# A change to a kernel

A Trainium2 kernel in Tile for eight cores. Each change is traced through the code before it is run; then its result is given, and at the end why.

## The inputs

From the reference program:

~~~python
kernel_name = 'mk_prb_d1_jaxref_r8_2d1c0c'
~~~

The reference program's inputs, by name, type and shape, before any split over the cores:

~~~text
L0_attn_x: bfloat16 [32, 256, 128]
L0_attn_wq: bfloat16 [16, 128, 8]
L0_attn_bq: bfloat16 [16, 1, 8]
L0_attn_wk: bfloat16 [16, 128, 8]
L0_attn_bk: bfloat16 [16, 1, 8]
L0_attn_wv: bfloat16 [16, 128, 8]
L0_attn_bv: bfloat16 [16, 1, 8]
L0_attn_wo: bfloat16 [128, 128]
L0_attn_bo: bfloat16 [128]
L0_ffn_W_r: bfloat16 [128, 128]
L0_ffn_W_k: bfloat16 [128, 128]
L0_ffn_W_v: bfloat16 [128, 128]
L0_ffn_mu_r: bfloat16 [128]
L0_ffn_mu_k: bfloat16 [128]
~~~

## The kernel

This version passes the check below.

~~~python
import numpy as np
import concourse.bass as bass
from concourse import mybir
from concourse.libnrt import (
    PhysicalAddress,
    get_dma_mask_from_physical,
    logical_to_physical_core_id,
)
F32 = mybir.dt.float32
BF16 = mybir.dt.bfloat16
ACT = mybir.ActivationFunctionType
ALU = mybir.AluOpType
ENG = mybir.EngineType
B, S, C, H, E = 4, 256, 128, 16, 8
EPS = 1e-5
SCALE = 1.0 / float(np.sqrt(E))
UNIT = 3
SAFE = 80.0 * float(np.sqrt(E))
AVN = 80
AVW = H * (E + 1) + AVN - (E + 1)
def input_shard_spec():
    return {"L0_attn_x": (("core_a", "core_b", "hbm"), None, None)}
def kernel(tc, ins, outs):
    nc = tc.nc
    out = outs[0]
    V, G, A, T, SY = nc.vector, nc.gpsimd, nc.scalar, nc.tensor, nc.sync
    const = tc.alloc_tile_pool(name="const", bufs=1)
    work = tc.alloc_tile_pool(name="work", bufs=1)
    slow = tc.alloc_tile_pool(name="slow", bufs=1)
    ppool = tc.alloc_tile_pool(name="ppool", bufs=6)
    ps_s = tc.alloc_tile_pool(name="ps_s", bufs=1, space=bass.MemoryType.PSUM)
    ps_av = tc.alloc_tile_pool(name="ps_av", bufs=1, space=bass.MemoryType.PSUM)
    ps_m = tc.alloc_tile_pool(name="ps_m", bufs=1, space=bass.MemoryType.PSUM)
    def ct(shape, dt, name):
        return const.tile(shape, dt, name=name)
    x_sb = [ct([128, 2, C], BF16, f"x{b}") for b in range(B)]
    xv = ins["L0_attn_x"].rearrange("b (p j) c -> b p j c", j=2)
    w, raw, mu = {}, {}, {}
    xqv = ins["L0_attn_x"].rearrange("b (j p o) c -> b o p j c", o=2, j=2)
    def load_x(eng, b):
        if b < B - 1:
            eng.dma_start(out=x_sb[b][:], in_=xv[b])
        else:
            for o in range(2):
                for a, z in ((0, 32), (32, 48), (48, 64)):
                    eng.dma_start(out=x_sb[b][64 * o + a:64 * o + z, :, :], in_=xqv[b, o][a:z])
    def load_w(eng, n):
        w[n] = ct([128, H, E], BF16, n)
        eng.dma_start(out=w[n][:], in_=ins["L0_attn_" + n].rearrange("h d e -> d h e"))
    bkq = ct([128, 2], BF16, "bkq")
    def load_bias(eng, n):
        c = "kq".index(n[1])
        eng.dma_start(out=bkq[:, c:c + 1], in_=ins["L0_attn_" + n].rearrange("h o e -> (h e) o"))
    bvB = ct([128, H * E], BF16, "bvB")
    def load_raw(eng, n, k):
        raw[n] = ct([128, 128], BF16, "raw_" + n)
        eng.dma_start(out=raw[n][:], in_=ins[k][:, :])
    def load_mu(eng, n):
        mu[n] = ct([128, 1], BF16, "mu" + n)
        eng.dma_start(out=mu[n][:], in_=ins["L0_ffn_mu_" + n].rearrange("(c o) -> c o", o=1))
    pat = np.zeros((128, 4), np.float32)
    for p in range(128):
        pat[p, (p % 32) // 8] = 1.0
    mask = ct([128, 4], F32, "mask")
    mh = nc.inline_tensor(pat)
    boB = ct([128, 128], BF16, "boB")
    load_x(SY, 0)
    load_w(A, "wk")
    load_w(SY, "wq")
    SY.dma_start(out=mask[:], in_=mh[:, :])
    load_bias(SY, "bq")
    load_bias(SY, "bk")
    load_x(SY, 1)
    load_w(SY, "wv")
    SY.dma_start(out=bvB[:], in_=ins["L0_attn_bv"].rearrange("h o e -> o (h e)").broadcast_to([128, H * E]))
    load_raw(SY, "wo", "L0_attn_wo")
    load_raw(SY, "wr", "L0_ffn_W_r")
    load_raw(SY, "wkf", "L0_ffn_W_k")
    load_raw(SY, "wvf", "L0_ffn_W_v")
    load_mu(SY, "r")
    load_mu(SY, "k")
    SY.dma_start(out=boB[:], in_=ins["L0_attn_bo"].rearrange("(o c) -> o c", o=1).broadcast_to([128, 128]))
    load_x(SY, 2)
    load_x(SY, 3)
    ident = ct([128, 128], BF16, "ident")
    G.memset(ident[:], 0.0)
    G.affine_select(out=ident[:], in_=ident[:], compare_op=ALU.not_equal, fill=1.0,
                    base=0, pattern=[[-1, 128]], channel_multiplier=1)
    zeros = ct([128, 256], BF16, "zeros")
    V.memset(zeros[:], 0.0)
    mhalf = ct([128, 2], F32, "mhalf")
    V.memset(mhalf[:], -0.5)
    warm = ct([1, 2], F32, "warm")
    ones = ct([1, 2], F32, "ones")
    V.memset(ones[:], 1.0)
    eps = ct([128, 1], F32, "eps")
    V.memset(eps[:], EPS)
    blk = ct([128, H], BF16, "blk")
    G.memset(blk[:], 1.0)
    G.affine_select(out=blk[:], in_=blk[:], compare_op=ALU.is_ge, fill=0.0,
                    base=0, pattern=[[-E, H]], channel_multiplier=1)
    G.affine_select(out=blk[:], in_=blk[:], compare_op=ALU.is_ge, fill=0.0,
                    base=E - 1, pattern=[[E, H]], channel_multiplier=-1)
    one = ct([128, 1], BF16, "one")
    V.memset(one[:], 1.0)
    e_col = ct([128, 1], F32, "e_col")
    V.memset(e_col[:], float(np.exp(SCALE)))
    xnT = [ct([128, 2, 130], BF16, f"xnT{b}") for b in range(B)]
    vflat = [ct([128, H * (E + 1) + AVW], BF16, f"vaug{b}") for b in range(B)]
    vaug = [t[:, 0:2 * H * (E + 1)].rearrange("p (t h e) -> p t h e", t=2, e=E + 1) for t in vflat]
    for b in range(B):
        V.memset(xnT[b][:, 1, 0:2], 0.0)
        V.memset(vaug[b][:, :, :, E:E + 1], 1.0)
        V.memset(vflat[b][:, 2 * H * (E + 1):], 0.0)
    def cur(b, j):
        return xnT[b][:, j, 2:130]
    xpT = ct([128, 2, 128], BF16, "xpT")
    G.memset(xpT[:, 0, 0:1], 0.0)
    def last_prev():
        x = both(B - 1)
        G.tensor_copy(out=xpT[:, :, 64:128], in_=x[:, :, 0:64])
        G.tensor_copy(out=xpT[:, :, 1:64], in_=x[:, :, 64:127])
        G.tensor_copy(out=xpT[:, 1, 0:1], in_=x[:, 0, 127:128])
    def prev(b, j):
        if b == B - 1:
            return xpT[:, j, :]
        return xnT[b][:, 0, 2:130] if j else xnT[b][:, 1, 1:129]
    def both(b):
        return xnT[b][:, :, 2:130]
    def misc(shape, dt=F32):
        return ps_m.tile(shape, dt, name="misc", tag="misc")
    bkm = ct([128, 1], F32, "bkm")
    xns, mvs, rstds, sts = {}, {}, {}, {}
    def ln_stats(b, j):
        if b not in sts:
            sts[b] = work.tile([128, 2, 6], F32, name=f"st{b}")
        V.bn_stats(out=sts[b][:, j, :], in_=x_sb[b][:, j, :])
    def ln_rstd(b):
        mvs[b] = work.tile([128, 2, 2], F32, name=f"mv{b}")
        rstds[b] = work.tile([128, 2], F32, name=f"rstd{b}")
        if b == 0:
            std = [work.tile([128, 1], F32, name=f"std{j}") for j in range(2)]
            for j in range(2):
                V.bn_aggr(out=mvs[b][:, j, :], in_=sts[b][:, j, :])
                A.activation(std[j][:], mvs[b][:, j, 1:2], ACT.Sqrt, bias=eps[:])
            A.activation(warm[:], ones[:], ACT.Exp)
            for j in range(2):
                V.reciprocal(out=rstds[b][:, j:j + 1], in_=std[j][:])
            return
        for j in range(2):
            V.bn_aggr(out=mvs[b][:, j, :], in_=sts[b][:, j, :])
        ve = work.tile([128, 2], F32, name=f"ve{b}")
        V.tensor_scalar(out=ve[:], in0=mvs[b][:, :, 1], scalar1=EPS, scalar2=None, op0=ALU.add)
        G.tensor_tensor(out=rstds[b][:], in0=ve[:], in1=mhalf[:], op=ALU.pow)
    def ln_xn(b):
        xns[b] = work.tile([128, 2, C], BF16, name=f"xn{b}")
        for j in range(2):
            V.tensor_scalar(out=xns[b][:, j, :], in0=x_sb[b][:, j, :], scalar1=mvs[b][:, j, 0:1],
                            scalar2=rstds[b][:, j:j + 1], op0=ALU.subtract, op1=ALU.mult)
    def ln(b):
        for j in range(2):
            ln_stats(b, j)
        ln_rstd(b)
    def half16(ps, n):
        return ps[:, 256 * n:256 * n + 256].bitcast(BF16).rearrange("p (a c) -> p a c", a=4)
    def xT(b, extra=(), names=(), o=None):
        bank = misc([128, 512])
        xp = half16(bank, 0)
        for j in range(2):
            T.transpose(xp[:, j, :], xns[b][:, j, :], ident[:])
        for n, (ab, j) in enumerate(extra):
            T.transpose(xp[:, 2 + n, :], atts[ab][:, j, :, :].rearrange("p h e -> p (h e)"), ident[:])
        weights_mm(xp[:, 2:4, :], names)
        po = bank[:, 256:512].rearrange("p (j d) -> p j d", j=2)
        if o is not None:
            o_mm(po, o)
        V.tensor_copy(out=both(b), in_=xp[:, 0:2, :])
        if b == B - 1:
            last_prev()
        if extra:
            keep_attT(xp[:, 2:2 + len(extra), :], extra)
        weights_out(xp[:, 2:4, :], names)
        if o is not None:
            o_out(po, o)
    def keep_attT(ps, which):
        t = work.tile([128, len(which), 128], BF16, name="attT{}{}".format(*which[0]))
        V.tensor_copy(out=t[:], in_=ps)
        kept.append(t)
        for n, key in enumerate(which):
            attTs[key] = t[:, n, :]
    kqs, qT, kT, qm = {}, {}, {}, {}
    def flat(n):
        return w[n][:].rearrange("c h e -> c (h e)")
    def qk(b):
        ps = misc([128, 2, 256])
        pk, pq = ps[:, 0, :], ps[:, 1, :]
        kqs[b] = work.tile([128, 2, 256], BF16, name=f"kq{b}")
        kT[b], qT[b] = kqs[b][:, 0, :], kqs[b][:, 1, :]
        qm[b] = work.tile([128, 4, 256], BF16, name=f"qm{b}")
        if b == 0:
            pqs = [ps_banks("pq", 2)[:, 0, 0:128], ps_av.tile([128, 128], F32, name="pq1", tag="av")[:]]
            pk_all = ps_banks("pk", 1)[:, 0, 0:256]
            for j in range(2):
                at = slice(128 * j, 128 * j + 128)
                T.matmul(pk[:, at], wkm[:].rearrange("c h e -> c (h e)"), cur(b, j), start=True, stop=True)
                T.matmul(pqs[j], flat("wq"), cur(b, j), start=True, stop=True)
            A.activation(km0[:], pk, ACT.Identity, bias=bkm[:])
            for j in range(2):
                V.tensor_scalar(out=qT[b][:, 128 * j:128 * j + 128], in0=pqs[j], scalar1=bkq[:, 1:2], scalar2=None, op0=ALU.add)
            T.matmul(pk_all, flat("wk"), both(b), start=True, stop=True)
            V.tensor_scalar(out=kT[b], in0=pk_all, scalar1=bkq[:, 0:1], scalar2=None, op0=ALU.add)
        else:
            T.matmul(pk, flat("wk"), both(b), start=True, stop=True)
            T.matmul(pq, flat("wq"), both(b), start=True, stop=True)
            V.tensor_tensor(out=kqs[b][:], in0=ps[:], in1=bkq[:].rearrange("p (n o) -> p n o", o=1).broadcast_to([128, 2, 256]),
                            op=ALU.add)
    mask_b = ct([128, 4, 256], BF16, "mask_b")
    wkm, km0 = ct([128, H, E], BF16, "wkm"), ct([128, 256], BF16, "km0")
    G.memset(wkm[:], 0.0)
    G.tensor_copy(out=wkm[:].rearrange("c (g i) e -> c g i e", i=4)[:, :, 0, :],
                  in_=w["wk"][:].rearrange("c (g i) e -> c g i e", i=4)[:, :, 0, :])
    def masked(b, variants=(1, 2, 3)):
        if b:
            V.tensor_tensor(out=qm[b][:], in0=mask_b[:], in1=qT[b].rearrange("p (o s) -> p o s", o=1).broadcast_to([128, 4, 256]),
                            op=ALU.mult)
        else:
            for i in variants:
                V.tensor_scalar(out=qm[b][:, i, :], in0=qT[b], scalar1=mask[:, i:i + 1], scalar2=None, op0=ALU.mult)
    def fill(n):
        ps = misc([128, 256])
        for _ in range(n):
            T.matmul(ps[:], zeros[:, 0:128], zeros[:], start=True, stop=True)
    sq, attTs, kept, avs, pts, pend = {}, {}, [], {}, {}, []
    def squares(b):
        sq[b] = work.tile([128, 2, 256], BF16, name=f"sq{b}")
        G.tensor_tensor(out=sq[b][:], in0=kqs[b][:], in1=kqs[b][:], op=ALU.mult)
    HH = H // 2
    def shifted_attention():
        k_all, q_all = (nc.dram_tensor(n, [B, 128, 256], BF16) for n in ("k_all", "q_all"))
        v_all = nc.dram_tensor("v_all", [B, 2, 2, 128, HH * (E + 1)], BF16)
        for b in range(B):
            G.dma_start(out=q_all[b, :, :], in_=qT[b])
            G.dma_start(out=k_all[b, :, :], in_=kT[b])
            att = slow.tile([128, 2, H, E], BF16, name="satt")
            for c in range(2):
                qs = slow.tile([128, 2, 64], BF16, name="qs")
                for j in range(2):
                    G.dma_start(out=qs[:, j, :], in_=q_all[b, 64 * c:64 * c + 64, 128 * j:128 * j + 128].rearrange("c s -> s c"))
                G.dma_start(out=v_all[b, c, :, :, :].rearrange("t p f -> p t f"),
                            in_=vaug[b][:, :, HH * c:HH * c + HH, :].rearrange("p t h e -> p t (h e)"))
                kb = slow.tile([128, HH, E, 256], BF16, name="skb", tag="all")
                G.dma_start(out=kb[:].rearrange("p h e t -> p (h e t)"),
                            in_=k_all[b, 64 * c:64 * c + 64, :].rearrange("(o r) t -> o (r t)", o=1).broadcast_to([128, 64 * 256]))
                sc = slow.tile([128, 2, HH, 256], F32, name="ssc")
                for j in range(2):
                    q4 = qs[:, j, :].rearrange("p (h o e) -> p h o e", h=HH, o=1)
                    for t in range(2):
                        pr = slow.tile([128, HH, 128, E], F32, name="spr", tag="prod")
                        G.tensor_tensor(out=pr[:], in0=kb[:, :, :, 128 * t:128 * t + 128].rearrange("p h e t -> p h t e"),
                                        in1=q4.broadcast_to([128, HH, 128, E]), op=ALU.mult)
                        V.tensor_reduce(out=sc[:, j, :, 128 * t:128 * t + 128], in_=pr[:], op=ALU.add,
                                        axis=mybir.AxisListType.X)
                vb = slow.tile([128, 256, HH, E + 1], BF16, name="svb", tag="all")
                G.dma_start(out=vb[:].rearrange("p t h e -> p (t h e)"),
                            in_=v_all[b, c, :, :, :].rearrange("(o t) p f -> o (t p f)", o=1).broadcast_to([128, 256 * HH * (E + 1)]))
                for j in range(2):
                    top = slow.tile([128, HH, 1], F32, name="stop")
                    V.tensor_reduce(out=top[:, :, 0], in_=sc[:, j, :, :], op=ALU.max, axis=mybir.AxisListType.X)
                    V.tensor_tensor(out=sc[:, j, :, :], in0=sc[:, j, :, :], in1=top[:].broadcast_to([128, HH, 256]), op=ALU.subtract)
                    p = slow.tile([128, HH, 1, 256], BF16, name="sp")
                    G.tensor_tensor(out=p[:, :, 0, :], in0=e_col[:].rearrange("p (o u) -> p o u", o=1).broadcast_to([128, HH, 256]),
                                    in1=sc[:, j, :, :], op=ALU.pow)
                    pv = slow.tile([128, HH, E + 1, 256], BF16, name="spv", tag="prod")
                    G.tensor_tensor(out=pv[:], in0=p[:].broadcast_to([128, HH, E + 1, 256]),
                                    in1=vb[:].rearrange("p t h e -> p h e t"), op=ALU.mult)
                    av = slow.tile([128, HH, E + 1], F32, name="sav")
                    V.tensor_reduce(out=av[:], in_=pv[:], op=ALU.add, axis=mybir.AxisListType.X)
                    rden = slow.tile([128, HH, 1], F32, name="srden")
                    V.reciprocal(out=rden[:], in_=av[:, :, E:E + 1])
                    V.tensor_tensor(out=att[:, j, HH * c:HH * c + HH, :], in0=av[:, :, 0:E],
                                    in1=rden[:].broadcast_to([128, HH, E]), op=ALU.mult)
            to = base[b] if b in base else xbs[b]
            for c in range(2):
                wb = slow.tile([128, 64, 128], BF16, name="swb", tag="all")
                G.dma_start(out=wb[:].rearrange("p d c -> p (d c)"), in_=ins["L0_attn_wo"][64 * c:64 * c + 64, :].rearrange(
                    "(o d) c -> o (d c)", o=1).broadcast_to([128, 64 * 128]))
                for j in range(2):
                    pr = slow.tile([128, 64, 128], F32, name="swr", tag="prod")
                    G.tensor_tensor(out=pr[:], in0=wb[:], in1=att[:, j, :, :].rearrange("p (o h) e -> p o (h e)", o=1).broadcast_to(
                        [128, 64, 128]), op=ALU.mult)
                    po = slow.tile([128, 64], F32, name="spo")
                    V.tensor_reduce(out=po[:], in_=pr[:], op=ALU.add, axis=mybir.AxisListType.X)
                    V.tensor_tensor(out=to[:, j, 64 * c:64 * c + 64], in0=po[:], in1=to[:, j, 64 * c:64 * c + 64], op=ALU.add)
    def fall_back(k, sp):
        shifted_attention()
        for t in kept:
            V.memset(t[:], 0.0)
        left = {b for b in range(B) if (b, 0) not in attTs}
        for b in left:
            V.memset(qm[b][:], 0.0)
            V.memset(vaug[b][:, :, :, 0:E], 0.0)
            V.memset(atts[b][:], 0.0)
            if b in avs:
                V.memset(avs[b][:], 0.0)
                for st in range(2):
                    V.memset(avs[b][:, st, 0:H * (E + 1)].rearrange("p (h e) -> p h e", e=E + 1)[:, :, E:E + 1], 1.0)
        V.memset(sp[:], 0.0)
        for u in {id(t): t for n, bk, t in pend + [(0, 0, pts[u]) for u in range(k - 1, k + 2)]}.values():
            V.memset(u[:], 1.0)
    th = {}
    def v_mm(ps, b):
        for j in range(2):
            T.matmul(ps[:, j, :], both(b)[:, j, :], flat("wv"), start=True, stop=True)
    def v_out(ps, b):
        V.tensor_tensor(out=vaug[b][:, :, :, 0:E], in0=ps.rearrange("p j (h e) -> p j h e", e=E),
                        in1=bvB[:].rearrange("p (o h e) -> p o h e", o=1, e=E).broadcast_to([128, 2, H, E]), op=ALU.add)
    def r_mm(ps, b):
        for j in range(2):
            T.matmul(ps[:, j, :], cur(b, j), wT["wr", 0][:], start=True, stop=False)
            T.matmul(ps[:, j, :], prev(b, j), wT["wr", 1][:], start=False, stop=True)
    def gates(bs):
        ps = misc([128, 2, 2, 128])
        for n, b in enumerate(bs):
            r_mm(ps[:, n, :, :], b)
        t = work.tile([128, 2, 2, 128], BF16, name=f"th{bs[0]}")
        A.activation(t[:], ps[:], ACT.Tanh, scale=0.5)
        for n, b in enumerate(bs):
            th[b] = t[:, n, :, :]
    def k_mm(ps, b):
        for j in range(2):
            T.matmul(ps[:, j, :], wT["wkf", 0][:], cur(b, j), start=True, stop=False)
            T.matmul(ps[:, j, :], wT["wkf", 1][:], prev(b, j), start=False, stop=True)
    def k_out(ps, b):
        kr = work.tile([128, 2, 128], BF16, name=f"kr{b}")
        V.tensor_scalar(out=kr[:], in0=ps, scalar1=0.0, scalar2=None, op0=ALU.max)
        kas[b] = work.tile([128, 2, 128], BF16, name=f"ka{b}")
        G.tensor_tensor(out=kas[b][:], in0=kr[:], in1=kr[:], op=ALU.mult)
    def o_mm(ps, b):
        for j in range(2):
            T.matmul(ps[:, j, :], kas[b][:, j, :], wT["wvf"][:], start=True, stop=True)
    def o_out(ps, b):
        t1s[b] = work.tile([128, 2, 128], F32, name=f"t1{b}")
        V.scalar_tensor_tensor(out=t1s[b][:], in0=th[b], scalar=1.0, in1=ps, op0=ALU.add, op1=ALU.mult)
        if b < B - 1:
            add_base(b, G if b < B - 2 else V)
    def add_base(b, eng):
        base[b] = work.tile([128, 2, 128], F32, name=f"base{b}")
        eng.tensor_tensor(out=base[b][:], in0=t1s[b][:], in1=xbs[b][:], op=ALU.add)
    def n_mm(ps, _):
        for b in range(B):
            for c in range(4):
                T.matmul(ps.rearrange("p a (c h) -> p (a c) h", h=H)[:, 4 * b + c, :],
                         sq[b][:].rearrange("e n s -> e (n s)")[:, 128 * c:128 * c + 128], blk[:], start=True, stop=True)
    def n_out(ps, _):
        top = work.tile([128, 1], F32, name="top")
        V.tensor_reduce(out=top[:], in_=ps.rearrange("p a c -> p (a c)"), op=ALU.max, axis=mybir.AxisListType.X)
        guard["safe"] = work.tile([128, 1], BF16, name="safe")
        V.tensor_scalar(out=guard["safe"][:], in0=top[:], scalar1=SAFE, scalar2=None, op0=ALU.is_le)
    def p_mm(ps, b):
        for j in range(2):
            T.matmul(ps[:, j, :], attTs[b, j], wT["wo"][:], start=True, stop=True)
    def p_out(ps, b):
        V.tensor_tensor(out=obs[b][0][:], in0=ps, in1=base[b][:], op=ALU.add)
    kas, t1s, base, guard = {}, {}, {}, {}
    stage = {"v": (v_mm, v_out), "k": (k_mm, k_out), "o": (o_mm, o_out), "n": (n_mm, n_out), "p": (p_mm, p_out)}
    def chunk_mm(*what):
        ps = misc([128, 2, 2, 128])
        for n, (s, b) in enumerate(what):
            stage[s][0](ps[:, n, :, :], b)
        return [lambda s=s, b=b, n=n: stage[s][1](ps[:, n, :, :], b) for n, (s, b) in enumerate(what)]
    def chunk(*what):
        for f in chunk_mm(*what):
            f()
    wT = {}
    def weights_mm(ps, names):
        for c, n in enumerate(names):
            T.transpose(ps[:, c, :], raw[n][:], ident[:])
    def weights_out(ps, names):
        for c, n in enumerate(names):
            if n in ("wr", "wkf"):
                k = "r" if n == "wr" else "k"
                omu = ct([128, 1], F32, "omu" + k)
                V.tensor_scalar(out=omu[:], in0=mu[k][:], scalar1=-1.0, scalar2=1.0, op0=ALU.mult, op1=ALU.add)
                wT[n, 0] = ct([128, 128], BF16, n + "T0")
                wT[n, 1] = ct([128, 128], BF16, n + "T1")
                V.tensor_scalar(out=wT[n, 0][:], in0=ps[:, c, :], scalar1=mu[k][:], scalar2=None, op0=ALU.mult)
                V.tensor_scalar(out=wT[n, 1][:], in0=ps[:, c, :], scalar1=omu[:], scalar2=None, op0=ALU.mult)
            else:
                wT[n] = ct([128, 128], BF16, n + "T")
                V.tensor_scalar(out=wT[n][:], in0=ps[:, c, :], scalar1=0.5 if n == "wvf" else 1.0,
                                scalar2=None, op0=ALU.mult)
    def weights(*names):
        ps = misc([128, len(names), 128], BF16)
        weights_mm(ps, names)
        weights_out(ps, names)
    xbs = {}
    def xb(b):
        xbs[b] = work.tile([128, 2, 128], F32, name=f"xb{b}")
        for j in range(2):
            G.tensor_tensor(out=xbs[b][:, j, :], in0=x_sb[b][:, j, :], in1=boB[:], op=ALU.add)
    obs = [[ct([128, 2, 128], BF16, f"ob{b}")] for b in range(B - 1)]
    obs.append([ct([128, 1, 128], BF16, f"ob{B - 1}_{j}") for j in range(2)])
    atts = {}
    for b in range(B):
        atts[b] = ct([128, 2, H, E], BF16, f"att{b}")
    def place(b, h):
        g, i = h // 4, h % 4
        return i * 4 + g if b < B - 1 else i // 2 * 8 + g * 2 + i % 2
    def norm(b):
        av = avs[b][:, :, 0:H * (E + 1)].rearrange("p j (h e) -> p j h e", e=E + 1)
        rden = work.tile([128, 2, H, 1], F32, name=f"rden{b}")
        V.reciprocal(out=rden[:], in_=av[:, :, :, E:E + 1])
        for j in range(2):
            dst = atts[b][:, j, :, :].rearrange("p (g i) e -> p i g e", i=4)
            src, by = (t.rearrange("p (i g) e -> p i g e", i=4) for t in
                       (av[:, j, :, 0:E], rden[:, j, :, :].broadcast_to([128, H, E])))
            V.tensor_tensor(out=dst, in0=src, in1=by, op=ALU.mult)
    def norm_last(j, at, halves_, g0, g1, between=lambda: None, wait=False):
        m, n = len(halves_), g1 - g0
        src = at[:, 0:2 * n * m * (E + 1)].rearrange("p (a h e) -> p a h e", a=m, e=E + 1)
        rden = work.tile([128, m, 2 * n, 1], F32, name=f"rden_last{j}{halves_[0]}{g0}")
        V.reciprocal(out=rden[:], in_=src[:, :, :, E:E + 1])
        between()
        dst = atts[B - 1][:, j, :, :].rearrange("p (g a c) e -> p a g c e", a=2, c=2)
        def products():
            for k, a in enumerate(halves_):
                V.tensor_tensor(out=dst[:, a, g0:g1, :, :], in0=src[:, k, :, 0:E].rearrange("p (g c) e -> p g c e", c=2),
                                in1=rden[:, k, :, :].broadcast_to([128, 2 * n, E]).rearrange("p (g c) e -> p g c e", c=2),
                                op=ALU.mult)
        if wait:
            return products
        products()
    def attT(which, more=None, bank=None):
        bank = misc([128, 512]) if bank is None else bank
        ps = half16(bank, 0)
        ps2 = bank[:, 256:512].rearrange("p (j d) -> p j d", j=2)
        for n, (b, j) in enumerate(which):
            T.transpose(ps[:, n, :], atts[b][:, j, :, :].rearrange("p h e -> p (h e)"), ident[:])
        if more:
            stage[more[0]][0](ps2, more[1])
            stage[more[0]][1](ps2, more[1])
        keep_attT(ps[:, 0:len(which), :], which)
        return bank
    def flag(bank):
        T.matmul(bank[0:1, 128:129], guard["safe"][:], one[:], start=True, stop=True)
        guard["unsafe"] = work.tile([1, 1], mybir.dt.int32, name="flag")
        V.tensor_scalar(out=guard["unsafe"][:], in0=bank[0:1, 128:129], scalar1=127.5, scalar2=None, op0=ALU.is_lt)
    def oproj(which, ps=None):
        ps = misc([128, len(which), 2, 128]) if ps is None else ps
        for n, (b, js) in enumerate(which):
            for j in js:
                T.matmul(ps[:, n, j, :], attTs[b, j], wT["wo"][:], start=True, stop=True)
        for n, (b, js) in enumerate(which):
            dst = obs[b][0] if b < B - 1 else obs[b][js[0]]
            a, z = js[0], js[-1] + 1
            V.tensor_tensor(out=dst[:], in0=ps[:, n, a:z, :], in1=base[b][:, a:z, :], op=ALU.add)
    J = (0, 1)
    banks = [(b, (4 * g + i,), (0, 1)) for b in range(B - 1) for i in range(4) for g in range(4)]
    banks += [(B - 1, (4 * g + i, 4 * g + i + 1), (st,)) for st in range(2) for i in (0, 2) for g in range(4)]
    units = [banks[k:k + UNIT] for k in range(0, len(banks), UNIT)]
    K = len(units)
    free = UNIT * ((K - 1) % 2)
    def parts(bank):
        b, hs, sts = bank
        n = 128 * len(sts)
        return [(h, tt, (2 * c + tt) * n, n) for c, h in enumerate(hs) for tt in range(2)]
    def ps_banks(name, first, n=1):
        return ps_s.tile([128, n, 512], F32, name=name, offset=2048 * first)
    def scores(k):
        u = units[k]
        sp = ps_banks("sp", UNIT * ((k + 1) % 2), len(u))
        work_list = [[(n, bk) + p for p in parts(bk)] for n, bk in enumerate(u)]
        for r in range(max(len(x) for x in work_list)):
            for lst in work_list:
                if r < len(lst):
                    n, (b, hs, sts), h, tt, off, cols = lst[r]
                    g, i = h // 4, h % 4
                    on_k = b == 0 and i == 0
                    T.matmul(sp[:, n, off:off + cols], (km0 if on_k else kT[b])[32 * g:32 * g + 32, tt * 128:(tt + 1) * 128],
                             qT[b][32 * g:32 * g + 32, 0:256] if on_k else
                             qm[b][32 * g:32 * g + 32, i, sts[0] * 128:sts[0] * 128 + cols],
                             start=True, stop=True, tile_position=(32 * g, 0))
        return sp
    def exps(u, sp):
        pt = ppool.tile([128, UNIT, 512], BF16, name="pt", tag="pt")
        n = len(u)
        A.activation(pt[:, 0:n, :], sp[:, 0:n, :], ACT.Exp, scale=SCALE)
        return pt
    halves = {}
    def av_bank(n, bank, pt, width):
        b, hs, sts = bank
        if b not in avs:
            avs[b] = ps_av.tile([128, 2, AVW], F32, name="av", tag="av")
            if b == B - 1:
                halves[0] = [avs[b][:, 0, 0:AVW], avs[b][:, 0, 8 * (E + 1):AVW]]
        for h, tt, off, cols in parts(bank):
            if tt:
                continue
            for c, st in enumerate(sts):
                at, vat = place(b, h) * (E + 1), h * (E + 1)
                dst = avs[b][:, st, at:at + width]
                if b == B - 1:
                    at = place(b, h) % 8 * (E + 1)
                    dst = halves[st][place(b, h) // 8][:, at:at + width]
                for t in range(2):
                    o = off + t * cols + c * 128
                    T.matmul(dst, pt[:, n, o:o + 128], vflat[b][:, vat + t * H * (E + 1):vat + t * H * (E + 1) + width],
                             start=(t == 0), stop=(t == 1))
    J = (0, 1)
    def warm_av(n):
        ps = ps_av.tile([128, 256], F32, name="warm_av", tag="av")
        for _ in range(n):
            T.matmul(ps[:], zeros[:, 0:128], zeros[:], start=True, stop=True)
    late = {0: lambda: warm_av(4), 12: lambda: gates((2, 3))}
    plan = {
        0: lambda: chunk(("v", 0)),
        1: lambda: weights("wvf", "wo"),
        2: lambda: xT(1, names=("wkf",)),
        3: lambda: qk(1),
        4: lambda: chunk(("v", 1), ("k", 0)),
        5: lambda: weights("wr"),
        6: lambda: xT(2),
        7: lambda: qk(2),
        8: lambda: gates((0, 1)),
        9: lambda: chunk(("v", 2), ("k", 1)),
        10: lambda: xT(3, [(0, 0), (0, 1)], o=0),
        11: lambda: qk(3),
    }
    def full_mask():
        G.tensor_copy(out=mask_b[:], in_=mask[:].rearrange("p (i o) -> p i o", o=1).broadcast_to([128, 4, 256]))
    after = {
        0: [lambda: ln_xn(1), full_mask],
        1: [lambda: squares(0)],
        3: [lambda: masked(1), lambda: xb(0)],
        2: [lambda: ln(2)],
        4: [lambda: ln_xn(2)],
        6: [lambda: squares(1)],
        8: [lambda: masked(2), lambda: ln(3), lambda: squares(2)],
        9: [lambda: ln_xn(3), lambda: xb(1)],
        11: [lambda: masked(3), lambda: squares(3), lambda: xb(2)],
        13: [lambda: chunk(("v", 3), ("k", 2)), lambda: xb(3)],
    }
    def values(limit_batch, width):
        done = []
        while pend and pend[0][1][0] <= limit_batch:
            n, bank, pt = pend.pop(0)
            av_bank(n, bank, pt, width)
            done.append(bank)
        return done
    with tc.manual_schedule(engines={ENG.PE, ENG.Activation, ENG.DVE, ENG.Pool}):
        sp = ps_banks("warm_sp", 0)
        def keep_warm(n):
            for c in range(n):
                T.matmul(sp[:, 0, 0:256], zeros[:, 0:128], zeros[:], start=True, stop=True)
        FLAG = 15
        ahead, ahead_chunk = {8, 10, 11, 13}, {}
        keep_warm(15)
        ln(0)
        ln_xn(0)
        for j in range(2):
            tp = ps_av.tile([128, 128], BF16, name="tp", tag="av") if j else misc([128, 128], BF16)
            T.transpose(tp[:], xns[0][:, j, :], ident[:])
            V.tensor_copy(out=cur(0, j), in_=tp[:])
        keep_warm(1)
        V.tensor_tensor(out=bkm[:], in0=bkq[:, 0:1], in1=mask[:, 0:1], op=ALU.mult)
        qk(0)
        keep_warm(3)
        masked(0, (1,))
        ln(1)
        masked(0, (2, 3))
        sps = {}
        def compute(k):
            if k not in sps:
                sps[k] = scores(k)
        def av_of(u, width):
            pend.extend((n, bk, pts[u]) for n, bk in enumerate(units[u]))
            first = pend[0][1][0]
            done = values(first, width)
            return first if done[-1] == banks[16 * first + 15] else None
        for k in range(FLAG - 1):
            compute(k)
            if k in ahead_chunk:
                compute(k + 1)
            if k in plan:
                plan[k]()
            if k not in pts:
                pts[k] = exps(units[k], sps[k])
            if k in ahead:
                compute(k + 1)
            if k in late:
                late[k]()
            if k >= 2:
                b = av_of(k - 2, AVN if k < 15 else 48)
                if b is not None:
                    norm(b)
            for f in after.get(k, []):
                f()
        k = FLAG - 1
        compute(k)
        compute(k + 1)
        bank = attT([(1, 0), (1, 1)], more=("n", None))
        pts[k] = exps(units[k], sps[k])
        av_of(k - 2, 48)
        k = FLAG
        compute(k + 1)
        flag(bank)
        av_of(k - 2, 48)
        pts[k] = exps(units[k], sps[k])
        pts[k + 1] = exps(units[k + 1], sps[k + 1])
        rest = chunk_mm(("k", 3), ("o", 1))
        compute(k + 2)
        av_of(k - 1, 48)
        unsafe = nc.values_load(guard["unsafe"][0:1, 0:1], engines=[ENG.DVE, ENG.Pool])
        with tc.If(unsafe != 0, preferred_fallthrough_block=False):
            fall_back(k, sps[k + 2])
        pts[k + 2] = exps(units[k + 2], sps[k + 2])
        for f in rest:
            f()
        av_of(k, 48)
        norm(2)
        compute(k + 3)
        pts[k + 3] = exps(units[k + 3], sps[k + 3])
        chunk(("p", 0), ("o", 2))
        def last_values(u, st, width=48):
            for n, bk in enumerate(units[u]):
                if bk[2] == (st,):
                    av_bank(n, bk, pts[u], width)
        last_values(K - 6, 0)
        compute(K - 3)
        pts[K - 3] = exps(units[K - 3], sps[K - 3])
        attT([(2, 0), (2, 1)], more=("p", 1))
        last_values(K - 5, 0)
        compute(K - 2)
        pts[K - 2] = exps(units[K - 2], sps[K - 2])
        last_values(K - 4, 0)
        ob2, t13 = chunk_mm(("p", 2), ("o", 3))
        ob2()
        norm_last(0, halves[0][0], (0, 1), 0, 4, t13)
        compute(K - 1)
        pts[K - 1] = exps(units[K - 1], sps[K - 1])
        halves[1] = [ps_banks(f"av_last{a}", UNIT * (K % 2) + 1 + a)[:, 0, :] for a in range(2)]
        last_values(K - 4, 1)
        last_values(K - 3, 1)
        at = ps_av.tile([128, 512], F32, name="at", tag="av")
        norm_last(1, halves[1][0], (0,), 0, 4, lambda: add_base(B - 1, V))
        attT([(B - 1, 0)], bank=at)
        last_values(K - 2, 1, E + 1)
        end = ps_banks("av_end", free + 2)[:, 0, :]
        def end_values():
            for c, h in enumerate(units[K - 1][0][1]):
                for t in range(2):
                    o, vat = (2 * c + t) * 128, t * H * (E + 1) + h * (E + 1)
                    T.matmul(end[:, c * (E + 1):(c + 1) * (E + 1)], pts[K - 1][:, 0, o:o + 128],
                             vflat[B - 1][:, vat:vat + E + 1], start=(t == 0), stop=(t == 1))
        first = norm_last(1, halves[1][1], (1,), 0, 3, wait=True)
        end_values()
        second = norm_last(1, end, (1,), 3, 4, wait=True)
        first()
        second()
        oproj([(B - 1, (0,))], ps_banks("po_half", free)[:, :, 0:256].rearrange("p n (j d) -> p n j d", j=2))
        attT([(B - 1, 1)])
        oproj([(B - 1, (1,))], ps_banks("po_last", free + 1)[:, :, 0:256].rearrange("p n (j d) -> p n j d", j=2))
    P64 = 64
    every = [ct([128, 8, 256], BF16, f"every{n}") for n in range(B - 1)]
    every += [ct([P64, 8, 256], BF16, f"every{n}") for n in (B - 1, B)]
    ov = out.rearrange("(r b) (p j) d -> b p r (j d)", b=B, j=2)
    pieces = [(ov[b], obs[b][0][:].rearrange("p j d -> p (j d)"), [(slice(0, 128), slice(0, 256))]) for b in range(B - 1)]
    pieces += [(ov[B - 1][P64 * n:P64 * n + P64], obs[B - 1][n][:, 0, :],
                [(slice(P64 * j, P64 * j + P64), slice(128 * j, 128 * j + 128)) for j in range(2)]) for n in range(2)]
    with tc.collective(replica_groups=[list(range(8))], shared_outs=[e[:] for e in every], sems=len(pieces)) as cc:
        for arm in tc.SwitchCoreId([ENG.Pool, ENG.SP]):
            rank = arm.logical % 8
            first = arm.logical - rank
            def phys(r):
                return logical_to_physical_core_id(first + r, arm.node_id_4, trn_type="TRN2")
            if rank == 0:
                cc.wait_entry_barrier(synchronizes=[e[:] for e in every])
                total = sum(bin(get_dma_mask_from_physical(phys(r), phys(0))).count("1") for r in range(1, 8))
                for n, (dst, src, parts_) in enumerate(pieces):
                    if n < B - 1:
                        SY.dma_start(out=dst[:, 0, :], in_=src)
                    else:
                        G.dma_start(out=dst[:, 0, :].rearrange("p (j d) -> j p d", j=2), in_=src)
                    cc.wait_inc(cc.sems[n], total * len(parts_), acquire=[every[n][:]])
                    SY.dma_start(out=dst[:, 1:8, :], in_=every[n][:, 1:8, :])
            else:
                pa = PhysicalAddress.from_phys(phys(0), node_id=arm.node_id_4)
                for n, (dst, src, parts_) in enumerate(pieces):
                    for rows, cols in parts_:
                        cc.remote_dma(every[n][:, rank, cols], src[rows, :],
                                      remote_sem=cc.sems[n], pid=pa.pnc, routing_id=pa.rid,
                                      dma_engine_mask=get_dma_mask_from_physical(phys(rank), phys(0)))
    for p in (ps_m, ps_av, ps_s, ppool, slow, work, const):
        p.release()
~~~

## The check

Each version is built for the chip and then run in the instruction-level simulator with its race detector on. The run must end, and the outputs must be finite and agree with the reference within bounds. A version can fail by a data race, a semaphore race, a deadlock, NaN or inf, wrong values, a read of memory that it has not written, or a refusal by the build. The simulator fills memory that was never written with NaN and refuses most reads of bytes that still belong to an earlier tile. Tile gives a tile its slot at its first write; tiles of one tag take their slots in the order in which the code first writes them, while other ready work may be reordered; a deadlock over slots is found when the kernel is built. The race detector takes semaphore waits and drains, with what follows from them, as order. Queue order serves between TensorE's matmuls and transposes, except in the row-tile case below; on another engine it does not order a compute instruction's write after an earlier compute instruction's read, whatever the distance. It also counts as data races, when nothing orders them, two engines on one PSUM bank and 32-partition quadrant, reads included; two matmuls from different row tiles of one tiling mode into one bank and quadrant; and two Pool instructions in which different Q7 cores both read or both write the same 16 partitions, the cores being counted from each operand's start partition. A wait on an engine's compute instruction covers its earlier compute instructions. Most reads of SBUF or PSUM bytes last written under another tensor's name are refused, padding included.

## Change 1, to the kernel above

~~~diff
--- before.py
+++ after.py
@@ -646,19 +646,25 @@
         attT([(B - 1, 0)], bank=at)
         last_values(K - 2, 1, E + 1)
         end = ps_banks("av_end", free + 2)[:, 0, :]
+        idle = ps_banks("idle", 0)[:, 0, 0:128]
+        def busy(n):
+            for _ in range(n):
+                T.matmul(idle, zeros[:, 0:128], zeros[:, 0:128], start=True, stop=True)
         def end_values():
             for c, h in enumerate(units[K - 1][0][1]):
                 for t in range(2):
                     o, vat = (2 * c + t) * 128, t * H * (E + 1) + h * (E + 1)
                     T.matmul(end[:, c * (E + 1):(c + 1) * (E + 1)], pts[K - 1][:, 0, o:o + 128],
                              vflat[B - 1][:, vat:vat + E + 1], start=(t == 0), stop=(t == 1))
-        first = norm_last(1, halves[1][1], (1,), 0, 3, wait=True)
+        norm_last(1, halves[1][1], (1,), 0, 3)
         end_values()
-        second = norm_last(1, end, (1,), 3, 4, wait=True)
-        first()
-        second()
+        busy(8)
+        src = end[:, 0:2 * (E + 1)].rearrange("p (h e) -> p h e", e=E + 1)
+        V.tensor_tensor(out=atts[B - 1][:, 1, H - 2:H, :], in0=src[:, :, 0:E], in1=src[:, :, E:E + 1].broadcast_to([128, 2, E]),
+                        op=ALU.divide)
         oproj([(B - 1, (0,))], ps_banks("po_half", free)[:, :, 0:256].rearrange("p n (j d) -> p n j d", j=2))
         attT([(B - 1, 1)])
+        busy(8)
         oproj([(B - 1, (1,))], ps_banks("po_last", free + 1)[:, :, 0:256].rearrange("p n (j d) -> p n j d", j=2))
     P64 = 64
     every = [ct([128, 8, 256], BF16, f"every{n}") for n in range(B - 1)]
~~~

### Trace

1. The diff, in order.
 - It adds `idle = ps_banks("idle", 0)[:, 0, 0:128]` in pool `ps_s`, byte offset 0 (bank 0), and `busy(n)`, n matmuls of `zeros` into it.
 - `norm_last(1, halves[1][1], (1,), 0, 3)` loses `wait=True`, so its products run at once.
 - `end_values()` is followed by `busy(8)`.
 - The `second` norm_last over `end` (reciprocal, then multiply) becomes one `V.tensor_tensor` with `ALU.divide`, writing `atts[B - 1][:, 1, H - 2:H, :]`. `first()` and `second()` go.
 - Another `busy(8)` stands between `attT([(B - 1, 1)])` and the last `oproj`.

2. Bank numbers. `banks` holds 3·16 + 2·2·4 = 64 entries. With UNIT = 3, K = 22, and unit 21 holds one entry. `free = 3 * (21 % 2)` = 3. Scores of unit 21 go to `UNIT * ((k + 1) % 2)` = 3·(22 % 2) = bank 0, one bank wide. Scores of unit 20 go to banks 3, 4 and 5. `av_last0` and `av_last1` take 3·(22 % 2) + 1 + a, banks 1 and 2. `av_end` is bank 5, `po_half` bank 3, `po_last` bank 4. So `idle` shares bank 0 only with the earlier `sp` tiles, the last being unit 21's.

3. Can `idle` overwrite scores that are still needed? Its first write is in the first `busy(8)`, after `end_values()`. The scores of unit 21 are read by `pts[K - 1] = exps(units[K - 1], sps[K - 1])`, issued earlier. `idle` gets its slot at its first write, and that waits for the release of the old tile, hence for the ACT read. The matmuls of `end_values` read `pts[K - 1]`, the output of that same activation, so PE has already waited for it. No cycle arises: the activation needs nothing issued after it. Closed.

4. Legality of the idle matmuls: stationary `zeros[:, 0:128]`, moving 128 columns, output 128 fp32 columns = 512 bytes of one bank, `start=True, stop=True`. `zeros` is written by `V.memset(zeros[:], 0.0)`. First trip, middle trip and eighth trip write the same region from the full row range, in TensorE queue order, with no row-tile difference among them. Nothing reads `idle`, and neither ACT nor DVE touches bank 0 afterwards. The second `busy(8)` repeats this while `po_last` is in bank 4. No collision is found.

5. The moved products. `src = at[:, 0:2 * n * m * (E + 1)]` with n = 3, m = 1 is columns 0:54 of bank 2. They belong to heads at places 8 to 13: `place(3, h)` = (i // 2)·8 + 2g + i % 2, which for i = 2, 3 and g = 0..2 gives 8..13. `last_values(K - 2, 1, E + 1)` supplies the remaining ones of these with exact width 9 in unit 20 (entries 60, 61 and 62, g = 0, 1, 2), so all 54 columns are written. The reciprocal writes `rden_last110`, and `products` multiplies with in0 in PSUM and in1 `rden`, an SBUF tile. The DVE read after write on `rden` is tracked by Tile. Issuing the products before `end_values` leaves PE on bank 5 and DVE on bank 2. Closed.

6. Does the divide write the right heads? Unit 21 is entry 63, (3, (14, 15), (1,)). `end_values` writes columns 0:9 for c = 0 and 9:18 for c = 1, each a two-matmul group: t = 0 starts and t = 1 accumulates. The groups run one after the other on disjoint columns, so the second start clears bits but not data of the first. `src` is `end[:, 0:18]` viewed [128, 2, 9], numerator 0:8 and denominator column 8, which is the ones column of `vaug`. The output is heads 14 and 15 of j = 1. The removed form wrote g = 3, a = 1, c = 0, 1, which is head 12 + 2 + c, the same. Shapes [128, 2, 8] agree on all three operands. The indices close well; the denominator is a sum of exponentials, above zero.

7. Where do the operands live? `end` comes from `ps_banks`, i.e. `ps_s`, which is declared `space=bass.MemoryType.PSUM`. `in0=src[:, :, 0:E]` is PSUM. `in1=src[:, :, E:E + 1].broadcast_to([128, 2, E])` is the same PSUM tile; the broadcast makes it a step-0 tensor operand, not a pointer scalar. So can one VectorE instruction take both? The Trainium skill's PSUM page states that a VectorE instruction may take at most one tensor input from PSUM, and that a second one is read as zeros on the chip with no error. It exempts pointer scalars, and this is not one: the denominator differs for two heads along the free dimension.

8. Is there precedent here for two PSUM tensors? `norm` uses `av` with `rden` (SBUF). `o_out` uses `th` (SBUF) with `ps`. `v_out` uses `ps` with `bvB`. `p_out` uses `ps` with `base`. The removed `second` used PSUM with `rden`. Every `tensor_tensor` or `scalar_tensor_tensor` in the printed code has at most one PSUM input, so this instruction is the first of its kind, and no line copies the denominator into SBUF first.

9. How would it surface? If the builder enforces the operand rule, the kernel stops before any run. If it did not, and the second input were modelled as zeros, x / 0 would give inf or NaN in `atts`. If neither were modelled, the values would be right. `ALU.divide` adds a smaller doubt; the Trainium skill does not say that this op is refused for `tensor_tensor`.

10. The rest: `attT([(B - 1, 1)])` reads `atts[3]` j = 1 after all three writes to it outside `fall_back` (a = 0 earlier, a = 1 groups 0..2, then the divide), tracked by tile. `po_half` and `po_last` are unchanged. No semaphore is touched.

11. Weighing: the idle matmuls, bank reuse and head indices hold. The divide with two PSUM tensor inputs breaks a stated operand rule on every schedule and is met first when the instruction is built. The forecast is a refusal by the build, with inf or NaN as the next likelihood.

Verdict before the run: the build refuses it (chance of passing: 17 in 100).

### Result

The version was refused by the build.

~~~text
AssertionError: tensor_tensor: in0 and in1 cannot both be in PSUM; an instruction reads at most one non-scalar input from PSUM (copy one to SBUF first)
~~~

## Trying a fix

Step 7 of the trace found this fault: in the new `V.tensor_tensor` with `ALU.divide`, the message's `in0` is `src[:, :, 0:E]` and its `in1` the broadcast of `src[:, :, E:E + 1]`, both views of the PSUM tile `end`. A repair has to bring the two denominators into SBUF before the divide.

~~~diff
--- before.py
+++ after.py
@@ -661,5 +661,7 @@
         busy(8)
         src = end[:, 0:2 * (E + 1)].rearrange("p (h e) -> p h e", e=E + 1)
-        V.tensor_tensor(out=atts[B - 1][:, 1, H - 2:H, :], in0=src[:, :, 0:E], in1=src[:, :, E:E + 1].broadcast_to([128, 2, E]),
+        den = work.tile([128, 2, 1], F32, name="den_end")
+        V.tensor_copy(out=den[:], in_=src[:, :, E:E + 1])
+        V.tensor_tensor(out=atts[B - 1][:, 1, H - 2:H, :], in0=src[:, :, 0:E], in1=den[:].broadcast_to([128, 2, E]),
                         op=ALU.divide)
         oproj([(B - 1, (0,))], ps_banks("po_half", free)[:, :, 0:256].rearrange("p n (j d) -> p n j d", j=2))
~~~

The divide now reads one PSUM tensor and one SBUF tensor, the operand mix of the removed multiply. The copy fills both columns of `den_end`, and Tile orders the divide after it. The tile adds 8 bytes per partition before padding, where the removed `rden` of the same shape stood. What remains open is whether `ALU.divide` is accepted in `tensor_tensor`, and whether `idle` in bank 0 hides an order fault. The former weighs most. Chance of passing: 77 in 100.

The patched version stopped with an error in the simulator.

~~~text
concourse.bass_interp.WorkerFailure: Worker process crashed during simulation: 1 (exit code 1), 2 (exit code 1), 3 (exit code 1), 4 (exit code 1), 5 (exit code 1), 6 (exit code 1), 7 (exit code 1), 8 (exit code 1)
Worker 1 raised NotImplementedError: DVE TensorTensor wait:S[DVE_88]>=273 out=[dt.bfloat16@att3_214_set+240:[[256, 128], [1, 16]]] in=[dt.float32@av_end_1540_set:[[512, 128], [9, 2], [1, 8]], dt.float32@den_end_1557_set:[[2, 128], [1, 2], [0, 8]]] op=AluOpType.divide  update:S[DVE_88]++1 layer=timed_kernel: divide has no VectorE implementation on trn2 (neuron-cc rejects it); use GpSimd
(The other workers' errors are in this exception's `raised`, and on stderr.)
~~~

### A second try, on top of the first

The run shows that the first cause was right and its fault is gone: in the new message the inputs are `av_end_1540_set` and `den_end_1557_set`, one in PSUM and one in SBUF. Another fault that the refusal hid now shows. The instruction is the same `V.tensor_tensor`, writing `att3_214_set+240`, that is 128 for j = 1 plus 14 heads of 8. Its op is `ALU.divide`, which the message says has no VectorE implementation on trn2. The change's `op=ALU.divide` line sets it off, and no other printed line uses that op. The message names GpSimd, but GpSimd cannot read `end` in PSUM, so the numerators would need a copy as well. One repair supplies the quotient by ops that VectorE has: `V.reciprocal` of the denominators into `den_end` in place of the copy, then `ALU.mult`, as `norm` does.

~~~diff
--- before.py
+++ after.py
@@ -662,7 +662,7 @@
         src = end[:, 0:2 * (E + 1)].rearrange("p (h e) -> p h e", e=E + 1)
         den = work.tile([128, 2, 1], F32, name="den_end")
-        V.tensor_copy(out=den[:], in_=src[:, :, E:E + 1])
+        V.reciprocal(out=den[:], in_=src[:, :, E:E + 1])
         V.tensor_tensor(out=atts[B - 1][:, 1, H - 2:H, :], in0=src[:, :, 0:E], in1=den[:].broadcast_to([128, 2, E]),
-                        op=ALU.divide)
+                        op=ALU.mult)
         oproj([(B - 1, (0,))], ps_banks("po_half", free)[:, :, 0:256].rearrange("p n (j d) -> p n j d", j=2))
         attT([(B - 1, 1)])
~~~

Both ops already run in `norm_last` on the same kinds of operand, from PSUM into an SBUF tile and then with a broadcast of it, so no refusal is left there. Heads 14 and 15 get the same values as in the passing kernel. The idle matmuls, the earlier products and the single `products` order stay as changed. The remaining risk is `idle` in bank 0, whose first write waits for the last exponential's read; trace step 3 holds. Chance of passing: 90 in 100.

The patched version passed the check.

The last run confirms that `V.reciprocal` with `ALU.mult` is built and simulated without a report; the patched version was not run on a chip. The patch cures both faults and adds no order beyond that of the multiply after the reciprocal it reads. It gives up the single divide for two instructions, and keeps both `busy(8)` calls, `idle` and the undeferred products. No run tested those parts alone. No other printed line needs the mend. The first try was too narrow in saying that a repair has to bring the denominators into SBUF: a copy of the numerators would have met the operand rule as well. The removed `rden` had the size of `den_end` but the shape [128, 1, 2, 1].

## Why change 1 failed

Two rules decide the case. The builder's message and the Trainium skill's PSUM page agree that a VectorE instruction takes at most one tensor input from PSUM. A broadcast along the free dimension stays such an input, since it is not a pointer scalar. The second rule comes from the simulator's message: on trn2 VectorE has no divide for `tensor_tensor`.

Before the change one form kept both rules. `norm_last` took the reciprocal of the denominators into `rden`, a `work` tile in SBUF, and multiplied by it.

On a chip. The build refuses this version, so no program exists and nothing reaches a chip.

The trace in hindsight. The forecast was right, and for the right cause. Step 7 decided it, by following both operands to `ps_s` and by noting that the broadcast denominator is no pointer scalar. Step 8 confirmed it against the other two-tensor instructions on VectorE.

Recounted and holding: 64 entries, 22 units, `free` = 3, `av_end` in bank 5, places 8 to 13 in 54 columns, heads 14 and 15. Step 5 is loose where it says that unit 20 supplies "the remaining ones" of places 8 to 13: entries 60, 61 and 62 supply all six of them.

The first result settles step 9 on the operand rule: the builder enforces it. The "smaller doubt" about `ALU.divide` in the same step proved to be a fault of its own. The build let the op through and the simulator stopped at it, so it showed only once the denominators were in SBUF. The idle matmuls and the bank reuse of steps 3 and 4 ran to the end in the patched version, with both `busy(8)` calls in place, and nothing was reported against them.

To carry over. When a reciprocal and a multiply are fused into one VectorE `tensor_tensor`, trace both tensor inputs to their pools: a broadcast view of a PSUM tile is still a PSUM tensor input, and only one is allowed. Then check that the engine has the fused op at all: a build that accepts `ALU.divide` does not show that VectorE can run it.
